# A change to a kernel

A Trainium2 kernel in raw Bass. Each change is traced through the code before it is run; then its result is given, and at the end why.

## The inputs

From the reference program:

~~~python
kernel_name = 'mk_flamingo_gated_d1_seqx_r4_21a56a'
~~~

The reference program's inputs, by name, type and shape:

~~~text
x: float32 [2, 1024, 256]
ctx_1024: float32 [2, 77, 256]
g_xattn: float32 [1]
g_ffn: float32 [1]
L0_xattn_Wq: float32 [256, 1024]
L0_xattn_Wkv: float32 [256, 2048]
L0_xattn_Wo: float32 [1024, 256]
L0_xattn_null_kv: float32 [2, 64]
L0_xattn_q_scale: float32 [64]
L0_xattn_k_scale: float32 [64]
L0_xattn_ln_in_g: float32 [256]
L0_xattn_ln_in_b: float32 [256]
L0_xattn_ln_ctx_g: float32 [256]
L0_xattn_ln_ctx_b: float32 [256]
L0_xattn_ln_out_g: float32 [256]
L0_xattn_ln_out_b: float32 [256]
L0_ffn_Wm: float32 [3072, 256]
L0_ffn_Wp: float32 [256, 3072]
L0_ffn_Wc1: float32 [64, 256]
L0_ffn_Wc2: float32 [3072, 64]
~~~

## The kernel

This version passes the check below. Parts that the changes do not touch are left out, as marked.

~~~python
from contextlib import ExitStack
import concourse.bass as bass
from concourse import mybir
F32 = mybir.dt.float32
F32R = mybir.dt.float32r
I32 = mybir.dt.int32
ALU = mybir.AluOpType
ACT = mybir.ActivationFunctionType
AX = mybir.AxisListType
P = 128
HEADS, HD = 16, 64
SCALE = 8.0
LN_EPS = 1e-5
NORM_EPS = 1e-12
R = 0.7
RSQRT_GUESS = float(0x5F3759DF)
SPREAD = 64
class Chain:
    def __init__(self, eng, sem):
        self.eng, self.sem, self.n = eng, sem, 0
    def put(self, instruction):
        self.n += 1
        instruction.then_inc(self.sem, 1)
    def do(self, instruction):
        self.put(instruction)
        self.eng.wait_ge(self.sem, self.n)
# ... lines 27 to 34 left out
def flamingo_block(nc, x, ctx_in, g_xattn, g_ffn, Wq, Wkv, Wo, null_kv, q_scale, k_scale,
                   ln_in_g, ln_in_b, ln_ctx_g, ln_ctx_b, ln_out_g, ln_out_b,
                   WmT, WpT, Wc1T, Wc2T, WqT, out):
    B, N, D = x.shape
    J = ctx_in.shape[1]
    KEYS = J + 1
    PACK = HEADS * KEYS
# ... lines 42 to 44 left out
    TILES = B * N // P
    TPB = TILES // B
    CT = 4
    CW = CT * P
    CH = TILES // CT
    CPB = CH // B
    DK = D // P
    FULL = WmT.shape[1]
    ITER = FULL // 3
    FT = ITER // P
    FTF = FULL // P
    HID = Wc1T.shape[1]
# ... lines 57 to 61 left out
    NEW_MAX = R * ITER * B
# ... lines 63 to 67 left out
    with es:
# ... lines 69 to 86 left out
        ident = place("ident", [P, P], F32)
        ones_b = place("ones_b", [P, P], F32)
        small = place("small", [P, SMALL], F32)
        part_i = place("part_i", [P, 1], I32)
        flag = place("flag", [1, 1], I32)
# ... lines 92 to 95 left out
        rT = place("rT", [HID, P], F32)
# ... lines 97 to 131 left out
        wm_raw = place("wm_raw", [P, DK, ITER], F32)
        wp_raw = place("wp_raw", [P, FT, D], F32)
# ... lines 134 to 147 left out
        Wmh = place("Wmh", [P, DK, ITER], F32R, o_a)
        Wml = place("Wml", [P, DK, ITER], F32R, o_a + DK * ITER * 4)
        assert 2 * DK * ITER * 4 <= 2 * AB
# ... lines 151 to 167 left out
        w_c2 = place("w_c2", [HID, FULL], F32, o_e)
        over = place("over", [P, FULL], F32, o_e + FULL * 4)
        assert 2 * FULL * 4 <= o_raw - o_e
        ck = place("ck", [P, FULL], F32, o_xn1)
        assert FULL * 4 <= QC * XN
        ps = es.enter_context(nc.psum_tensor("ps", [P, 8, 512], F32))
# ... lines 174 to 177 left out
        BC = (3, 4)
# ... lines 179 to 183 left out
        def cols(name, n):
            col[name] = slice(used[0], used[0] + n)
            used[0] += n
            return small[:, col[name]]
        XG = [(0, 4), (4, 8), (8, 12), (12, 16)]
        RG = [(0, 4), (4, 8), (8, 12), (12, 16)]
        gates = cols("gates", 2)
        tg = cols("tg", 2)
        par = cols("par", 14)
# ... lines 193 to 196 left out
        qk = cols("qk", 1)
        st_x = cols("st_x", 6 * (TILES - CT)).rearrange("p (k s) -> p k s", k=TILES - CT)
        mv_x = cols("mv_x", 2 * (TILES - CT)).rearrange("p (k s) -> p k s", k=TILES - CT)
        vr_x = cols("vr_x", 2 * (TILES - CT)).rearrange("p (s k) -> p s k", s=2)
        rs_all = cols("rs_all", B + TILES)
        nb_all = cols("nb_all", B + TILES)
        rs_x, nb_x = rs_all[:, B:], nb_all[:, B:]
        st_n = cols("st_n", 18).rearrange("p (n s) -> p n s", n=3)
        mv_n = cols("mv_n", 12).rearrange("p (q n s) -> p q n s", q=2, n=3)
        var_n = cols("var_n", 6).rearrange("p (q n) -> p q n", q=2)
        rs_n = cols("rs_n", 3 * (TILES + 3)).rearrange("p (t n) -> p t n", n=3)
        nb_n = cols("nb_n", 3 * (TILES + 3)).rearrange("p (t n) -> p t n", n=3)
        rt_n = cols("rt_n", 6).rearrange("p (q n) -> p q n", q=2)
        rs_f, nb_f = (a[:, 3:, 2] for a in (rs_n, nb_n))
        ss = cols("ss", TILES * HEADS)
        rq = cols("rq", TILES * HEADS)
        rqt = cols("rqt", CT * HEADS)
        den = cols("den", 2 * HEADS).rearrange("p (a h) -> p a h", a=2)
        rden = cols("rden", 2 * HEADS).rearrange("p (a h) -> p a h", a=2)
        kss = cols("kss", B * HEADS)[0:KEYS]
# ... lines 217 to 226 stand in the diff
            nbytes = 4
            for s in shape[1:]:
                nbytes *= s
            nbytes = (nbytes + 31) // 32 * 32
            g_at[0] += nbytes
            assert g_at[0] <= o_end, name
            return place(name, shape, dt, g_at[0] - nbytes)
        TOK = CH * CW
        gx = later("gx", [P, DK, TOK])
        gn = later("gn", [P, DK, TOK])
        ghm = later("ghm", [P, CH, CW])
        gwm = later("gwm", [P, DK, P])
        gwp = later("gwp", [P, D])
        grow = later("grow", [P, FULL])
        gtmp = later("gtmp", [P, FULL])
        geq = later("geq", [P, FULL])
        gidx = later("gidx", [P, FULL])
        gidx_i = later("gidx_i", [P, FULL], I32)
# ... lines 245 to 259 left out
        y_out = [sem(f"y_out{c}") for c in range(CH)]
# ... lines 261 to 268 left out
        pe_q, squared, ss_ready, rq_max, rq_guess, rq_ready = map(
            sem, ("pe_q", "squared", "ss_ready", "rq_max", "rq_guess", "rq_ready"))
# ... lines 271 to 277 left out
        filled, pe_par, z_first = sem("filled"), sem("pe_par"), sem("z_first")
        wm_hi, wm_lo, wp_hi, wp_lo = map(sem, ("wm_hi", "wm_lo", "wp_hi", "wp_lo"))
        zf_ready, pe_cT, xc_hi, xc_lo = map(sem, ("zf_ready", "pe_cT", "xc_hi", "xc_lo"))
        pe_h, h_hi, h_lo, pe_y, y_ready = map(sem, ("pe_h", "h_hi", "h_lo", "pe_y", "y_ready"))
# ... lines 282 to 287 left out
        search_pe, search_dve, ck_copied, flag_ready = map(
            sem, ("search_pe", "search_dve", "ck_copied", "flag_ready"))
        g_w, g_h, g_relu, g_y, g_add, g_small, g_pe, g_copy, g_iota, g_out, g_sum, g_z, g_turn = map(
            sem, ("g_w", "g_h", "g_relu", "g_y", "g_add", "g_small", "g_pe", "g_copy", "g_iota", "g_out", "g_sum",
# ... lines 292 to 295 left out
        g_out2 = [sem(f"g_out{c}") for c in range(CH)]
# ... lines 297 to 320 left out
        def general_dve(dve):
# ... lines 322 to 326 left out
            dve.wait_ge(g_iota, 3)
# ... lines 328 to 334 left out
            for t in range(TILES):
                dve.tensor_scalar(z[:, 0, :], resid[:, t, :], rs_f[:, t:t + 1], nb_f[:, t:t + 1],
                                  ALU.mult, ALU.add).then_inc(g_z, 1)
# ... lines 338 to 343 left out
            dve.sem_inc(g_y, CH)
            dve.sem_inc(g_relu, CH)
            dve.sem_inc(g_add, CH)
            K = 24 + 4 * B * FTF
            with dve.Fori(0, 3) as s:
                at = [2]
                def do(ins):
                    at[0] += 1
                    ins.then_inc(g_sum, 1)
                    dve.wait_ge(g_sum, s * K + at[0])
                do(dve.memset(gn[:, :, :], 0.0))
                dve.memset(gs[:, 30:31], 0.0)
                with dve.Fori(0, FTF) as j:
                    n0 = CH * (s * FTF + j)
                    for c in range(CH):
                        dve.wait_ge(g_y, n0 + CH + c + 1)
# ... lines 360 to 362 left out
                        dve.tensor_tensor(dst, dst, src, ALU.add).then_inc(g_add, 1)
                dve.wait_ge(g_add, CH * (s * FTF + FTF) + CH)
                do(dve.tensor_reduce(gp, gn[:, :, :].rearrange("p k (b t) -> p (k b) t", b=B), AX.X, ALU.add))
                dve.tensor_scalar(gp, gp, 1.0 / N, None, ALU.mult).then_inc(g_small, 1)
# ... lines 367 to 371 left out
                for b in range(B):
# ... lines 373 to 376 left out
                    with dve.Fori(0, FTF) as j:
# ... lines 378 to 381 left out
                        link(dve.tensor_scalar(gtmp[:, :], grow[:, :], mine, None, ALU.is_gt, ALU.add,
                                               accum_out=gs[:, 16:17]), 1)
# ... lines 384 to 406 left out
            for t in range(TILES):
# ... lines 408 to 410 left out
                dve.scalar_tensor_tensor(gout[:, t // CT % 2, t % CT, :], ps[:, t % 2, 0:D], tg[:, 1:2],
                                         resid[:, t, :], ALU.mult, ALU.add).then_inc(g_out, 1)
        @block.sync
        def _(sp):
# ... lines 415 to 438 left out
            sp.dma_start(wp_raw[:, :, :], wp_v[:, 0:FT, :]).then_inc(wm_in, 16)
            sp.dma_start(wm_raw[:, :, :], wm_v[:, :, 0:ITER]).then_inc(wm_in, 16)
            sp.wait_ge(pe_vw, TILES)
            sp.dma_start(w_c2[:, :], Wc2T).then_inc(wc_in, 16)
# ... lines 443 to 454 left out
            sp.wait_ge(flag_ready, 1)
            go = sp.value_load(flag[0:1, 0:1])
            with sp.If(go > 0):
                with sp.Fori(0, 3) as s:
                    with sp.Fori(0, FTF) as j:
                        sp.wait_ge(g_y, CH * (s * FTF + j) + CH)
# ... lines 461 to 470 left out
        def _(pool):
# ... lines 472 to 475 left out
            with nc.allow_non_contiguous_dma(reason="the null key for every head"):
                for b in range(B):
                    pool.dma_start(kn[J:KEYS, b, :].rearrange("o (h d) -> o h d", h=HEADS),
                                   null_kv[0:1, :].unsqueeze(1).to_broadcast([1, HEADS, HD])).then_inc(nullk_in, 16)
# ... lines 480 to 493 left out
            def add_attention(s):
# ... lines 495 to 499 left out
                pool.tensor_tensor(resid[:, s, :], resid[:, s, :], u[:, s % 2, :],
                                   ALU.add).then_inc(x1_ready, 1)
# ... lines 502 to 510 left out
            pool.iota(part_i[:, :], pattern=[[0, 1]], base=0, channel_multiplier=1).then_inc(g_iota, 1)
# ... lines 512 to 531 left out
            for t in range(9, TILES):
                pool.wait_ge(y_scaled, t - 8)
                pool.tensor_tensor(yo[:, t // CT % 2, t % CT, :], yo[:, t // CT % 2, t % CT, :], resid[:, t, :],
                                   ALU.add).then_inc(y_added, 1)
            pool.wait_ge(flag_ready, 1)
            go = pool.value_load(flag[0:1, 0:1])
            with pool.If(go > 0):
                pool.iota(gidx_i[:, :], pattern=[[1, FULL]], base=0, channel_multiplier=0).then_inc(g_iota, 1)
                pool.iota(gfid_i[:, :], pattern=[[P, FTF]], base=0, channel_multiplier=1).then_inc(g_iota, 1)
                pool.wait_ge(g_iota, 3)
# ... lines 542 to 544 left out
        def _(act):
# ... lines 546 to 610 left out
            def squares(i):
                act.wait_ge(pe_q, i + 1)
                if i:
                    act.wait_ge(ss_ready, i)
                b0 = QP[i][0]
                act.activation(sq[:, :], ps[:, b0:b0 + 2, :].rearrange("p b n -> p (b n)"),
                               ACT.Square).then_inc(squared, 1)
# ... lines 618 to 656 left out
            def probs_high(s, g):
                if s < 0:
                    return
                k0, k1 = PG[g]
                n = len(PG) * s + g
                act.wait_ge(pe_pT, n + 1)
                act.activation(ph[:, k0:k1, :],
                               ps[:, BT[n % 2], 0:P * (k1 - k0)].rearrange("p (m t) -> p m t", t=P),
                               ACT.Copy).then_inc(p_hi, 1)
            def ffn_in(f, k0=0, k1=CT):
                act.wait_ge(rs_ready, CT * f + k1 + 1)
                if f:
                    act.wait_ge(pe_cT, DK * f)
                else:
                    act.wait_ge(pe_xT, QC)
                for k in range(k0, k1):
                    s = CT * f + k
                    act.activation(z[:, k, :], resid[:, s, :], ACT.Identity, scale=rs_f[:, s:s + 1],
                                   bias=nb_f[:, s:s + 1]).then_inc(zf_ready, 1)
            def xc_high(f):
                for h in range(DK):
                    act.wait_ge(pe_cT, DK * f + h + 1)
                    act.activation(xch[f][:, h, :], ps[:, BCF[f][h], :], ACT.Copy).then_inc(xc_hi, 1)
            def hidden_high(n):
                f, j = n // FT, n % FT
                act.wait_ge(pe_h, n + 1)
                act.activation(hh[f][:, j, :], ps[:, hidden_bank(n), :], ACT.Relu,
                               accum_out=hs[:, j, f:f + 1]).then_inc(h_hi, 1)
            def wm_high(h):
                act.wait_ge(wm_in, 32)
                act.wait_ge(pe_scores, 3 * TPB)
                act.activation(Wmh[:, h, :], wm_raw[:, h, :], ACT.Copy).then_inc(wm_hi, 1)
            def wp_high(h):
                act.wait_ge(pe_q, TILES)
                act.activation(Wph[:, 4 * h:4 * h + 4, :], wp_raw[:, 4 * h:4 * h + 4, :], ACT.Copy).then_inc(wp_hi, 1)
# ... lines 692 to 704 left out
            squares(0)
            squares(1)
            key_blocks(0)
            key_blocks(1)
            squares(2)
# ... lines 710 to 712 left out
            squares(3)
# ... lines 714 to 718 left out
            squares(4)
            for n in range(6, 12):
                a_high(n)
            squares(5)
# ... lines 723 to 725 left out
            squares(6)
# ... lines 727 to 729 left out
            squares(7)
            for t in range(1, TILES):
                n = {9: 0, 10: 4, 13: 8, 14: 12}.get(t)
                probs_high(t - 1, 0)
                probs_high(t - 1, 1)
                exps(t)
                if t in TURN:
                    xn_high(TURN[t])
                if n is not None:
                    hidden_high(n)
# ... lines 740 to 746 stand in the diff
                if t == 9:
                    wp_high(0)
                if t >= 2:
# ... lines 750 to 761 stand in the diff
                if t >= 2:
# ... lines 763 to 770 stand in the diff
                    xc_high(1)
                if t == 14:
                    ffn_in(2)
# ... lines 774 to 783 stand in the diff
            ffn_in(3, 0, 2)
            hidden_high(2 * FT)
            ffn_in(3, 2, 3)
            hidden_high(2 * FT + 1)
            row_norms(t + 2)
            hidden_high(2 * FT + 2)
            ffn_in(3, 3, 4)
            for j in range(3, 6):
                hidden_high(2 * FT + j)
            xc_high(3)
# ... lines 794 to 797 left out
            act.wait_ge(h_lo, FT * CH)
            for n, bank in enumerate((0, 5, 3)):
                act.wait_ge(search_pe, 3 + n)
                act.activation(ck[:, ITER * n:ITER * n + ITER], ps[:, bank:bank + 2, :].rearrange("p b n -> p (b n)"),
                               ACT.Copy).then_inc(ck_copied, 1)
            act.wait_ge(tanh_done, 1)
            for t in range(9, TILES):
                if t == 12:
                    act.wait_ge(y_out[1], 16)
                act.wait_ge(pe_y, t + 1)
                act.activation(yo[:, t // CT % 2, t % CT, :], ps[:, y_bank(t), 0:D], ACT.Copy,
                               scale=tg[:, 1:2]).then_inc(y_scaled, 1)
            act.wait_ge(flag_ready, 1)
            go = act.value_load(flag[0:1, 0:1])
            with act.If(go > 0):
                with act.Fori(0, 3) as s:
                    with act.Fori(0, FTF) as j:
                        for c in range(CH):
                            act.wait_ge(g_h, CH * (s * FTF + j) + c + 1)
                            act.wait_ge(g_y, CH * (s * FTF + j) + CH)
                            act.sem_inc(held, 1)
                            act.activation(ghm[:, c, :], ps[:, c, :], ACT.Relu,
                                           scale=gmask[:, 0, c // CPB, bass.ds(j, 1)]).then_inc(g_relu, 1)
# ... lines 821 to 827 left out
        def _(dve):
            chain = Chain(dve, dve_chain)
            do, put = chain.do, chain.put
# ... lines 831 to 834 left out
            def variances_in(b0, n, ctx):
                if ctx:
                    put(dve.tensor_scalar(vr_x[0:J, 0, 0:B], mv_x[0:J, 0:B, 1], LN_EPS, None, ALU.add))
                do(dve.tensor_scalar(vr_x[:, 0, b0:b0 + n], mv_x[:, b0:b0 + n, 1], 1.0 + LN_EPS, LN_EPS * LN_EPS,
                                     ALU.mult, ALU.add))
            def first_norm():
                dve.memset(vr_x[:, :, 0:B], 1.0).then_inc(filled, 1)
                dve.memset(mv_x[:, 0:B, :], 0.0).then_inc(filled, 1)
                dve.wait_ge(filled, 2)
                dve.wait_ge(ctx_dma, 16)
                for b in range(B):
                    put(dve.bn_stats(st_x[0:J, b, :], cx[:, b, :]))
                dve.wait_ge(x_in[0], 16)
                for k in range(CT):
                    (put if k < CT - 1 else do)(dve.bn_stats(st_x[:, B + k, :], resid[:, k, :]))
                for b in range(B):
                    put(dve.bn_aggr(mv_x[0:J, b, :], st_x[0:J, b, :]))
                for k in range(CT):
                    (put if k < CT - 1 else do)(dve.bn_aggr(mv_x[:, B + k, :], st_x[:, B + k, :]))
# ... lines 854 to 858 left out
            def later_stats(g):
                t0, t1 = XG[g]
                dve.wait_ge(x_in[g], 16)
                for t in range(t0, t1):
                    put(dve.bn_stats(st_x[:, t - CT, :], resid[:, t, :]))
            def later_norm():
                n = TILES - CT
                dve.wait_ge(dve_chain, chain.n)
                for k in range(n):
                    (put if k < n - 1 else do)(dve.bn_aggr(mv_x[:, k, :], st_x[:, k, :]))
# ... lines 869 to 872 left out
            def context():
                for b in range(B):
                    dve.tensor_scalar(cz[:, b, :], cx[:, b, :], rs_all[0:J, b:b + 1], nb_all[0:J, b:b + 1],
                                      ALU.mult, ALU.add).then_inc(cz_ready, 1)
            def xn_whole(c):
# ... lines 878 to 881 left out
                for k in range(DK):
                    dve.tensor_scalar(xf[:, k, :], ps[:, XB[c], QW * k:QW * k + QW], in_gb[:, 0, k:k + 1],
                                      in_gb[:, 1, k:k + 1], ALU.mult, ALU.add).then_inc(xn_full, 1)
            def sum_squares(i):
                dve.wait_ge(squared, i + 1)
                dve.tensor_reduce(ss[:, HEADS * i:HEADS * i + HEADS], sq[:, :].rearrange("p (h d) -> p h d", d=HD),
                                  AX.X, ALU.add).then_inc(ss_ready, 1)
            def sums_max(r):
                t0, t1 = RG[r]
                dve.wait_ge(ss_ready, t1)
                v = ss[:, HEADS * t0:HEADS * t1]
                dve.tensor_scalar(v, v, NORM_EPS * NORM_EPS, None, ALU.max).then_inc(rq_max, 1)
            def query_norms(r):
# ... lines 895 to 899 left out
                dve.scalar_tensor_tensor(y, tt, 1.5, y, ALU.add, ALU.mult).then_inc(rq_ready, 1)
            def scale_scores(t, g):
                h0, n = SG[g]
                if g == 0:
                    dve.wait_ge(rq_ready, [i for i, (a, b) in enumerate(RG) if a <= t < b][0] + 1)
# ... lines 905 to 928 left out
            def variances(t):
                n0, n1 = norms(t)
                par = t % 2
                dve.tensor_scalar(var_n[:, par, n0:n1], mv_n[:, par, n0:n1, 1], LN_EPS, None,
                                  ALU.add).then_inc(var_ready, 1)
            def inverse_roots(t):
# ... lines 935 to 940 left out
                do(dve.scalar_tensor_tensor(y, tt, 1.5, y, ALU.add, ALU.mult))
                dve.scalar_tensor_tensor(nb_n[:, t, n0:n1], mv_n[:, par, n0:n1, 0], -1.0, y,
                                         ALU.mult, ALU.mult).then_inc(rs_ready, 1)
            def probs_low(s, g):
                if s < 0:
                    return
                k0, k1 = PG[g]
                n = len(PG) * s + g
                dve.wait_ge(p_hi, n + 1)
                dve.tensor_tensor(pl[:, k0:k1, :],
                                  ps[:, BT[n % 2], 0:P * (k1 - k0)].rearrange("p (m t) -> p m t", t=P),
                                  ph[:, k0:k1, :].bitcast(F32), ALU.subtract).then_inc(p_lo, 1)
            def xc_low(f):
                for h in range(DK):
                    dve.wait_ge(xc_hi, DK * f + h + 1)
                    dve.tensor_tensor(xcl[f][:, h, :], ps[:, BCF[f][h], :],
                                      xch[f][:, h, :].bitcast(F32), ALU.subtract).then_inc(xc_lo, 1)
            def context_turned():
                dve.wait_ge(pe_czT, 1)
                for k in range(DK):
                    dve.tensor_scalar(cT[:, k, :], ps[:, 5, B * J * k:B * J * k + B * J],
                                      cx_gb[:, 0, k:k + 1], cx_gb[:, 1, k:k + 1],
                                      ALU.mult, ALU.add).then_inc(cT_ready, 1)
            def null_values():
                dve.wait_ge(zeroed, 2)
                for s in range(2):
                    half = slice(HD * s, HD * s + HD)
                    at = P + KEYS * s + J
                    dve.tensor_copy(VB[half, :, :, at:at + 1].rearrange("p i b o -> p (i b) o"),
                                    nv[half, :].unsqueeze(1).to_broadcast([HD, PAIRS * B, 1])).then_inc(nullv_put, 1)
            def key_sums(b):
                dve.wait_ge(k_squared, b + 1)
                do(dve.tensor_reduce(
                    krt[:, HEADS * b:HEADS * b + HEADS], ksq[:, b, :].rearrange("p (h d) -> p h d", d=HD),
                    AX.X, ALU.add))
                if b == B - 1:
                    dve.tensor_scalar(kss, krt, NORM_EPS * NORM_EPS, None, ALU.max).then_inc(kss_ready, 1)
            def scale_keys():
# ... lines 979 to 981 left out
                do(dve.scalar_tensor_tensor(krk, krt, 1.5, krk, ALU.add, ALU.mult))
                for b in range(B):
                    kv = kn[:, b, :].rearrange("p (h d) -> p h d", d=HD)
                    dve.tensor_tensor(kv, kv, krk[:, HEADS * b:HEADS * b + HEADS].unsqueeze(2).to_broadcast(
                        [KEYS, HEADS, HD]), ALU.mult).then_inc(khat_ready, 1)
# ... lines 987 to 997 left out
            def hidden_low(n):
                f, j = n // FT, n % FT
                dve.wait_ge(h_hi, n + 1)
# ... lines 1001 to 1004 left out
                dve.tensor_tensor(Wml[:, h, :], wm_raw[:, h, :], Wmh[:, h, :].bitcast(F32),
                                  ALU.subtract).then_inc(wm_lo, 1)
            def add_ffn(t):
                f, k = t // CT, t % CT
                if f >= 2 and k == 0:
                    dve.wait_ge(y_out[f - 2], 16)
# ... lines 1011 to 1016 stand in the diff
            context_turned()
            xn_whole(0)
            for h in range(DK):
                dve.wait_ge(wq_hi, h + 1)
                dve.tensor_tensor(Wql[:, h, :], wq_raw[:, h, :], Wqh[:, h, :].bitcast(F32),
                                  ALU.subtract).then_inc(wq_lo, 1)
# ... lines 1023 to 1027 left out
            sum_squares(0)
            later_stats(1)
            later_stats(2)
            sum_squares(1)
            later_stats(3)
            later_norm()
            sum_squares(2)
            for n in range(3):
                a_low(n)
            sum_squares(3)
# ... lines 1038 to 1043 left out
            sum_squares(4)
            for n in range(6, 12):
                a_low(n)
            sum_squares(5)
            for n in range(len(VWJ)):
                values_low(n)
            sum_squares(6)
# ... lines 1051 to 1055 left out
            sum_squares(7)
            for t in range(1, TILES):
# ... lines 1058 to 1062 left out
                probs_low(t - 1, 0)
                probs_low(t - 1, 1)
# ... lines 1065 to 1069 left out
                probs_low(t - 1, 2)
                if y is not None:
                    add_ffn(y)
                if n is not None:
                    hidden_low(n + 1)
                if t in (7, 8):
                    wm_low(t - 7)
                if t >= 2:
# ... lines 1078 to 1110 stand in the diff
            stats(t, 2)
            variances(t)
            inverse_roots(t)
            add_ffn(7)
            for j in range(2):
                hidden_low(2 * FT + j)
            t += 1
            stats(t, 2)
            variances(t)
            hidden_low(2 * FT + 2)
            inverse_roots(t)
            for j in range(3, 6):
                hidden_low(2 * FT + j)
            xc_low(3)
            for j in range(6, FT):
# ... lines 1126 to 1169 stand in the diff
                general_dve(dve)
            with dve.Else():
                dve.nop()
        @block.tensor
        def _(pe):
            def three(dst, lh, ll, rh, rl, first, last):
                pe.matmul(dst, lh, rh, start=first, stop=False)
                pe.matmul(dst, lh, rl, start=False, stop=False)
                return pe.matmul(dst, ll, rh, start=False, stop=last)
            def turn_x(c):
# ... lines 1180 to 1185 left out
                elif c == 2:
                    pe.wait_ge(squared, 3)
                elif c == 4:
                    pe.wait_ge(a_lo, 11)
                elif c >= 5:
                    pe.wait_ge(squared, TPB + 2 * (c - 5))
                for h in range(DK):
                    for k in range(QT):
                        at = QW * h + P * k
                        mm = pe.transpose(ps[:, XB[c], at:at + P], z[:, (QT * c + k) % CT, P * h:P * h + P], ident[:, :])
                mm.then_inc(pe_xT, 1)
            def queries(i, halves=(0, 1)):
                c, k0 = i // QT, P * (i % QT)
                if 0 in halves:
# ... lines 1200 to 1204 left out
                    elif i == 1:
                        pe.wait_ge(k_copied, 4)
                    elif i == 2:
                        pe.wait_ge(squared, 2)
                    elif i == 3:
                        pe.wait_ge(kb_put, 4 * B)
                    elif i == 4:
                        pe.wait_ge(xn_full, DK * 4)
                    elif i == 5:
# ... lines 1214 to 1216 left out
                if 1 in halves and i in (8, 10, 12):
                    pe.wait_ge(xn_full, DK * (6 + (i - 8) // 2))
                for n in halves:
# ... lines 1220 to 1223 left out
                if 1 in halves:
                    mm.then_inc(pe_q, 1)
            def turn_parameters():
                pe.wait_ge(gb_in, 16 * 4)
                pe.wait_ge(par_in, 16 * 6)
                pe.transpose(ps[:, 7, 0:7], rows[0:7, 0:P], ident[0:7, 0:7])
                pe.transpose(ps[:, 7, 7:11], rows[0:4, P:2 * P], ident[0:4, 0:4]).then_inc(pe_par, 1)
            def context_turn():
                pe.wait_ge(cz_ready, B)
                for k in range(DK):
                    for b in range(B):
                        mm = pe.transpose(ps[:, 5, J * (B * k + b):J * (B * k + b) + J],
                                          cz[:, b, P * k:P * k + P], ident[0:J, 0:J])
# ... lines 1237 to 1245 left out
            def values():
                pe.wait_ge(wv_in, 16)
                for g, (i0, n) in enumerate(VG):
# ... lines 1249 to 1258 left out
            def key_turns(b):
                pe.wait_ge(khat_ready, b + 1)
                for i in range(PAIRS):
# ... lines 1262 to 1268 left out
                    pe.transpose(ps[:, KTB[b][i // 4], KEYS * (i % 4):KEYS * (i % 4) + KEYS],
                                 kn[:, b, P * i:P * i + P], ident[0:KEYS, 0:KEYS]).then_inc(pe_kT, 1)
# ... lines 1271 to 1286 left out
            def values_times_wo(n):
# ... lines 1288 to 1297 left out
                elif n >= 4:
                    pe.wait_ge(vw_lo, n - 3)
                for r in range(2):
                    lo, hi = P * (m + r), min(P * (m + r) + P, PACK)
                    pairs = [i for i in range(PAIRS) if PAIRW * i < hi and PAIRW * (i + 1) > lo]
                    for i in pairs:
                        at = P + lo - PAIRW * i
# ... lines 1305 to 1307 left out
            def scores(t, g):
                c, k0, b = t // QT, P * (t % QT), t // TPB
# ... lines 1310 to 1320 left out
            def attend(s, g):
                if s < 0:
                    return
                b = s // TPB
# ... lines 1325 to 1333 left out
            def turn_probs(s, g):
# ... lines 1335 to 1337 left out
                if g == 0:
# ... lines 1339 to 1342 left out
                    for f, after in enumerate((8, 12)):
# ... lines 1344 to 1348 left out
                for m in range(k0, k1):
                    mm = pe.transpose(ps[:, BT[n % 2], P * (m - k0):P * (m - k0) + P],
                                      E[:, s % 2, P * m:P * m + P], ident[:, :])
                mm.then_inc(pe_pT, 1)
            def turn_ffn_in(f, after):
# ... lines 1354 to 1356 left out
                elif f == 2:
# ... lines 1358 to 1360 left out
                for h in range(DK):
                    for k in range(CT):
                        mm = pe.transpose(ps[:, BCF[f][h], P * k:P * k + P], z[:, k, P * h:P * h + P], ident[:, :])
                    mm.then_inc(pe_cT, 1)
            def hidden_tile(n):
# ... lines 1366 to 1373 left out
                elif n in (8, 9, 16, 17):
                    pe.wait_ge(y_ready, {8: 3, 9: 4, 16: 5, 17: 6}[n])
                elif n in (18, 19):
                    pe.wait_ge(p_lo, 3 * TILES)
                else:
                    pe.wait_ge(h_lo, n - 1 if n < 16 else n - 3)
                for k in range(DK):
                    w = slice(P * j, P * j + P)
# ... lines 1382 to 1394 stand in the diff
                elif t == 7:
                    pe.wait_ge(xc_lo, DK * 3)
                elif t == 8:
# ... lines 1398 to 1410 stand in the diff
            turn_x(0)
            keys(0)
            turn_x(1)
            keys(1)
            values()
            queries(0)
# ... lines 1417 to 1438 left out
            for t in range(1, TILES):
# ... lines 1440 to 1447 left out
                if t <= TPB:
                    queries(TPB - 1 + t, (0,))
                elif n is not None:
                    hidden_tile(n)
                elif y is not None:
                    project(y)
# ... lines 1454 to 1459 left out
                if t <= TPB:
                    queries(TPB - 1 + t, (1,))
                elif n is not None:
                    hidden_tile(n + 2)
                    hidden_tile(n + 3)
                elif y is not None:
                    project(y + 1)
# ... lines 1467 to 1471 left out
            project(6)
            attend(t - 1, 0)
            turn_probs(t - 1, 2)
            attend(t - 1, 1)
            attend(t - 1, 2)
            project(7)
            for j in range(6):
                hidden_tile(2 * FT + j)
# ... lines 1480 to 1523 stand in the diff
                for t in range(TILES):
                    pe.wait_ge(g_z, 2 * t + 1)
                    for k in range(DK):
                        mm = pe.transpose(ps[:, t % 2, P * k:P * k + P], z[:, 0, P * k:P * k + P], ident[:, :])
                    mm.then_inc(g_turn, 1)
                with pe.Fori(0, 3) as s:
                    pe.wait_ge(g_small, s * G_SMALL + 1)
                    pe.sem_inc(held, 1)
                    with pe.Fori(0, FTF) as j:
                        n0 = CH * (s * FTF + j)
                        pe.wait_ge(g_w, (s * FTF + j) * 32 + 32)
                        pe.wait_ge(g_relu, n0 + CH)
                        for c in range(CH):
# ... lines 1537 to 1540 left out
                        for c in range(CH):
                            pe.wait_ge(g_relu, n0 + CH + c + 1)
                            pe.wait_ge(g_add, n0 + CH + c - 1)
# ... lines 1544 to 1553 left out
                    for b in range(B):
                        if b:
                            pe.wait_ge(g_small, s * G_SMALL + 3 + b)
                        for j in range(6):
                            mm = pe.matmul(ps[:, j, :], gr[:, b, :], w_c2[:, 512 * j:512 * j + 512],
# ... lines 1559 to 1562 left out
                        for j in range(FTF):
                            mm = pe.transpose(ps[:, 6, j:j + 1], grow[0:1, P * j:P * j + P], ident[0:1, 0:1])
# ... lines 1565 to 1568 left out
                for t in range(TILES):
                    if t >= 2:
                        pe.wait_ge(g_out, t - 1)
                    for k in range(DK):
                        mm = pe.transpose(ps[:, t % 2, P * k:P * k + P], gx[:, k, P * t:P * t + P], ident[:, :])
# ... lines 1574 to 1602 left out
~~~

## The check

Each version is built for the chip and then run in the instruction-level simulator with its race detector on. The run must end, and the outputs must be finite and agree with the reference within bounds. A version can fail by a data race, a semaphore race, a deadlock, NaN or inf, wrong values, a read of memory that it has not written, or a refusal by the build. The simulator fills memory that was never written with NaN and refuses most reads of bytes that still belong to an earlier tile. The race detector takes semaphore waits and drains, with what follows from them, as order. Queue order serves between TensorE's matmuls and transposes, except in the row-tile case below; on another engine it does not order a compute instruction's write after an earlier compute instruction's read, whatever the distance. It also counts as data races, when nothing orders them, two engines on one PSUM bank and 32-partition quadrant, reads included; two matmuls from different row tiles of one tiling mode into one bank and quadrant; and two Pool instructions in which different Q7 cores both read or both write the same 16 partitions, the cores being counted from each operand's start partition. A wait on an engine's compute instruction covers its earlier compute instructions. Most reads of SBUF or PSUM bytes last written under another tensor's name are refused, padding included.

## Change 1, to the kernel above

~~~diff
--- before.py
+++ after.py
@@ -217,10 +217,10 @@
         krk = cols("krk", B * HEADS)[0:KEYS]
         krt = cols("krt", B * HEADS)[0:KEYS]
         hs = cols("hs", FT * CH).rearrange("p (j c) -> p j c", j=FT)
-        hb = cols("hb", FT * B).rearrange("p (j b) -> p j b", j=FT)
         plT = cols("plT", DK * B).rearrange("p (k b) -> p k b", k=DK)
         srch = cols("srch", 16)
         cmax = cols("cmax", 3)
+        onec = cols("onec", 1)
         assert used[0] <= SMALL, used[0]
         g_at = [o_xn]
         def later(name, shape, dt=F32):
@@ -740,7 +740,12 @@
                 probs_high(t - 1, 2)
                 if n is not None:
                     hidden_high(n + 1)
+                if t == 8:
+                    ffn_in(0)
                 attention_out(t - 1)
+                if t == 8:
+                    squares(TPB - 1 + t)
+                    xc_high(0)
                 if t == 7:
                     wm_high(0)
                     wm_high(1)
@@ -750,12 +755,10 @@
                     row_norms(t)
                 if t in NORMS:
                     query_norms(NORMS[t])
-                if t <= TPB:
+                if t < TPB:
                     if t + 1 in TURN:
                         norm_x(TURN[t + 1])
                     squares(TPB - 1 + t)
-                if t == 8:
-                    xc_high(0)
                 if n is not None:
                     hidden_high(n + 2)
                     hidden_high(n + 3)
@@ -763,8 +766,6 @@
                     norm_out(t - 2)
                 if t == 9:
                     wp_high(1)
-                if t == 7:
-                    ffn_in(0)
                 if t == 11:
                     ffn_in(1)
                 if t == 12:
@@ -774,10 +775,11 @@
                 if t == 15:
                     xc_high(2)
             t = TILES
+            for g in range(2):
+                probs_high(t - 1, g)
             row_norms(t)
+            probs_high(t - 1, 2)
             norm_out(t - 2)
-            for g in range(3):
-                probs_high(t - 1, g)
             attention_out(t - 1)
             row_norms(t + 1)
             norm_out(t - 1)
@@ -1011,6 +1013,14 @@
                 dve.wait_ge(pe_y, t + 1)
                 dve.scalar_tensor_tensor(yo[:, f % 2, k, :], ps[:, y_bank(t), 0:D], tg[:, 1:2],
                                          resid[:, t, :], ALU.mult, ALU.add).then_inc(y_ready, 1)
+            def partition_ids():
+                pid, thr = srch[:, 3:4], srch[:, 4:5]
+                dve.memset(onec, 1.0).then_inc(filled, 1)
+                dve.wait_ge(g_iota, 1)
+                do(dve.tensor_copy(pid, part_i[:, :]))
+                do(dve.tensor_scalar(thr, pid, SPREAD - 0.5, -float(SPREAD), ALU.is_gt, ALU.mult))
+                do(dve.tensor_tensor(srch[:, 10:11], pid, thr, ALU.add))
+                do(dve.tensor_scalar(pid, srch[:, 10:11], 1.0, None, ALU.add))
             first_norm()
             context()
             parameters()
@@ -1078,33 +1088,36 @@
                     stats(t, 1)
                     stats(t, 2)
                     variances(t)
+                if t == TPB:
+                    sum_squares(TPB - 1 + t)
+                    dve.wait_ge(ss_ready, TILES)
+                    xc_low(0)
                 if t in NORMS:
                     sums_max(NORMS[t])
                 if t >= 2:
                     inverse_roots(t)
                 if t in NORMS:
                     query_norms(NORMS[t])
-                if t <= TPB:
+                if t < TPB:
                     sum_squares(TPB - 1 + t)
                 if n is not None:
                     hidden_low(n + 2)
                     hidden_low(n + 3)
                 if y is not None:
                     add_ffn(y + 1)
-                if t == 8:
-                    dve.wait_ge(ss_ready, TILES)
-                    xc_low(0)
                 if t == 12:
                     xc_low(1)
                 if t == 15:
                     xc_low(2)
+            partition_ids()
             t = TILES
+            for g in range(2):
+                probs_low(t - 1, g)
             stats(t, 1)
             stats(t, 2)
             variances(t)
             inverse_roots(t)
-            for g in range(3):
-                probs_low(t - 1, g)
+            probs_low(t - 1, 2)
             add_ffn(6)
             t += 1
             stats(t, 1)
@@ -1126,44 +1139,40 @@
                 hidden_low(2 * FT + j)
             for j in range(FT):
                 hidden_low(3 * FT + j)
-            dve.tensor_reduce(hb[:, :, :], hs[:, :, :].rearrange("p j (b c) -> p j b c", b=B), AX.X,
-                              ALU.add).then_inc(search_dve, 1)
+            bm, lo, w, pid, thr, cnt, ind, c_old, c_new, met = (srch[:, n:n + 1] for n in range(10))
+            pid_0, need = srch[:, 10:11], srch[:, 11:12]
             add_ffn(8)
-            bm, lo, w, pid, thr, cnt, ind, c_old, c_new, short = (srch[:, n:n + 1] for n in range(10))
             dve.wait_ge(search_pe, 1)
-            dve.tensor_scalar(plT[:, :, :].rearrange("p k b -> p (k b)"), ps[:, BC[0], 0:DK * B], 1.0 / N, None,
-                              ALU.mult).then_inc(search_dve, 1)
+            dve.tensor_tensor(plT[:, :, :], ps[:, BC[0]:BC[0] + DK, 0:CH:CPB], ps[:, BC[0]:BC[0] + DK, 1:CH:CPB], ALU.add).then_inc(search_dve, 1)
             dve.wait_ge(search_pe, 2)
             for b in range(B):
                 dve.tensor_scalar(rT[:, HD * b:HD * b + HD], ps[0:HID, BC[1], b:b + 1].to_broadcast([HID, HD]),
-                                  0.0, None, ALU.max).then_inc(search_dve, 1)
-            dve.wait_ge(g_iota, 1)
-            do(dve.tensor_copy(pid, part_i[:, :]))
-            do(dve.tensor_scalar(thr, pid, SPREAD - 0.5, -float(SPREAD), ALU.is_gt, ALU.mult))
-            do(dve.scalar_tensor_tensor(pid, pid, 1.0, thr, ALU.add, ALU.add))
-            for n in range(3):
-                dve.wait_ge(ck_copied, n + 1)
-                (put if n < 2 else do)(dve.tensor_reduce(cmax[:, n:n + 1], ck[:, ITER * n:ITER * n + ITER], AX.X, ALU.max,
-                                      apply_absolute_value=True))
+                                  1.0 / N, 0.0, ALU.mult, ALU.max).then_inc(search_dve, 1)
+            for n, bank in enumerate((0, 5, 3)):
+                dve.wait_ge(search_pe, 3 + n)
+                (put if n < 2 else do)(dve.tensor_reduce(cmax[:, n:n + 1], ps[:, bank:bank + 2, :].rearrange(
+                    "p b n -> p (b n)"), AX.X, ALU.max, apply_absolute_value=True))
             do(dve.tensor_reduce(bm, cmax, AX.X, ALU.max))
             put(dve.tensor_scalar(lo, bm, -1.01, -1e-30, ALU.mult, ALU.add))
             do(dve.tensor_scalar(w, bm, 2.02 / SPREAD, 2e-30 / SPREAD, ALU.mult, ALU.add))
-            for n in range(2):
-                do(dve.tensor_scalar(thr, pid, w, lo, ALU.mult, ALU.add))
-                do(dve.tensor_scalar(over[:, :], ck[:, :], thr, None, ALU.is_gt, ALU.add, accum_out=cnt))
-                dve.tensor_scalar(ind, cnt, ITER - 0.5, None, ALU.is_gt).then_inc(search_dve, 1)
-                dve.wait_ge(search_pe, 6 + n)
-                do(dve.tensor_scalar(lo, ps[:, BC[0], 0:1], w, lo, ALU.mult, ALU.add))
-                do(dve.tensor_scalar(w, w, 1.0 / SPREAD, None, ALU.mult))
-            put(dve.tensor_scalar(over[:, 0:ITER], ck[:, 0:ITER], lo, None, ALU.is_gt, ALU.add, accum_out=c_old))
-            do(dve.tensor_scalar(over[:, ITER:FULL], ck[:, ITER:FULL], lo, None, ALU.is_gt, ALU.add, accum_out=c_new))
+            do(dve.tensor_scalar(thr, pid, w, lo, ALU.mult, ALU.add))
+            dve.wait_ge(ck_copied, 3)
+            do(dve.tensor_scalar(over[:, :], ck[:, :], thr, None, ALU.is_gt, ALU.add, accum_out=cnt))
+            dve.tensor_scalar(ind, cnt, ITER - 0.5, None, ALU.is_gt).then_inc(search_dve, 1)
+            do(dve.tensor_scalar(bm, w, 1.0 / SPREAD, None, ALU.mult))
+            dve.wait_ge(search_pe, 6)
+            do(dve.tensor_scalar(lo, ps[:, BC[0], 0:1], w, lo, ALU.mult, ALU.add))
+            do(dve.tensor_scalar(thr, pid_0, bm, lo, ALU.mult, ALU.add))
+            put(dve.tensor_scalar(over[:, 0:ITER], ck[:, 0:ITER], thr, None, ALU.is_gt, ALU.add, accum_out=c_old))
+            do(dve.tensor_scalar(over[:, ITER:FULL], ck[:, ITER:FULL], thr, None, ALU.is_gt, ALU.add, accum_out=c_new))
             do(dve.tensor_tensor(cnt, c_old, c_new, ALU.add))
-            dve.tensor_scalar(short, cnt, ITER - 0.5, None, ALU.is_lt).then_inc(search_dve, 1)
+            dve.tensor_scalar(ind, cnt, ITER - 0.5, None, ALU.is_gt).then_inc(search_dve, 1)
+            dve.wait_ge(search_pe, 7)
+            do(dve.tensor_scalar(met, ps[:, BC[0], 0:1], pid, None, ALU.is_equal))
+            dve.tensor_tensor(c_new, c_new, met, ALU.mult).then_inc(search_dve, 1)
             dve.wait_ge(search_pe, 8)
-            do(dve.tensor_copy(srch[0:1, 10:12], ps[0:1, BC[1], 0:2]))
-            do(dve.tensor_scalar(srch[0:1, 12:13], srch[0:1, 11:12], float(FULL), srch[0:1, 10:11],
-                                 ALU.mult, ALU.add))
-            dve.tensor_scalar(flag[:, :], srch[0:1, 12:13], NEW_MAX, None, ALU.is_gt).then_inc(flag_ready, 1)
+            do(dve.tensor_scalar(need[0:1], ps[0:1, BC[1], 1:2], -float(FULL), float(FULL * B), ALU.mult, ALU.add))
+            dve.tensor_scalar(flag[:, :], ps[0:1, BC[1], 0:1], need[0:1], NEW_MAX, ALU.add, ALU.is_gt).then_inc(flag_ready, 1)
             dve.wait_ge(flag_ready, 1)
             go = dve.value_load(flag[0:1, 0:1])
             with dve.If(go > 0):
@@ -1382,13 +1391,17 @@
                     mm = three(ps[:, hidden_bank(n), :], Wmh[:, k, w], Wml[:, k, w],
                                xch[f][:, k, :], xcl[f][:, k, :], k == 0, k == DK - 1)
                 mm.then_inc(pe_h, 1)
-            def project(t):
+            def project(t, halves=(0, 1)):
                 f, k = t // CT, t % CT
-                if t == 0:
+                if 0 not in halves:
+                    pass
+                elif t == 0:
                     pe.wait_ge(wp_lo, 2)
                 if t < 6:
                     pe.wait_ge(h_lo, FT * f + FT)
-                if t in (2, 3, 5, 10):
+                if 0 not in halves:
+                    pass
+                elif t in (2, 3, 5, 10):
                     pe.wait_ge(y_ready, t - 1)
                 elif t > 10:
                     pe.wait_ge(y_scaled, t - 10)
@@ -1398,13 +1411,14 @@
                     pe.wait_ge(y_ready, 7)
                 elif t == 9:
                     pe.wait_ge(o_copied, TILES)
-                for j in range(FT):
+                for j in range(FT // 2 * halves[0], FT // 2 * (halves[-1] + 1)):
                     if t >= 8:
                         pe.wait_ge(h_lo, FT * f + j + 1)
                     w = slice(P * k, P * k + P)
                     mm = three(ps[:, y_bank(t), 0:D], hh[f][:, j, w], hl[f][:, j, w],
                                Wph[:, j, :], Wpl[:, j, :], j == 0, j == FT - 1)
-                mm.then_inc(pe_y, 1)
+                if 1 in halves:
+                    mm.then_inc(pe_y, 1)
             pe.wait_ge(consts, 1)
             turn_parameters()
             context_turn()
@@ -1480,44 +1494,49 @@
             turn_ffn_in(3, t)
             for j in range(6, FT):
                 hidden_tile(2 * FT + j)
+            def pooled_sums(j):
+                pe.wait_ge(h_hi, 3 * FT + j + 1)
+                for k in range(DK):
+                    mm = pe.matmul(ps[:, BC[k], 0:CH], wp_raw[:, j, P * k:P * k + P], hs[:, j, :],
+                                   start=j == 0, stop=j == FT - 1)
+                if j == FT - 1:
+                    mm.then_inc(search_pe, 1)
+            def candidates():
+                pe.wait_ge(search_dve, 1 + B)
+                for j, bank in enumerate((0, 1, 5, 6, 3, 4)):
+                    mm = pe.matmul(ps[:, bank, :], rT[:, :], w_c2[:, 512 * j:512 * j + 512], start=True, stop=True)
+                    if j % 2:
+                        mm.then_inc(search_pe, 1)
+            def count(n):
+                pe.wait_ge(search_dve, 2 + B + n)
+                pe.wait_ge(ck_copied, 3)
+                pe.matmul(ps[:, BC[0], 0:1], ones_b[:, :], srch[:, 6:7], start=True, stop=True).then_inc(search_pe, 1)
             for j in range(FT):
                 hidden_tile(3 * FT + j)
-            project(8)
+                if j >= 2:
+                    pooled_sums(j - 2)
+            project(8, (0,))
+            pooled_sums(FT - 2)
+            pooled_sums(FT - 1)
+            project(8, (1,))
             pe.wait_ge(search_dve, 1)
-            for k in range(DK):
-                for j in range(FT):
-                    mm = pe.matmul(ps[:, BC[0], B * k:B * k + B], wp_raw[:, j, P * k:P * k + P], hb[:, j, :],
-                                   start=j == 0, stop=j == FT - 1)
-            mm.then_inc(search_pe, 1)
-            pe.wait_ge(search_dve, 2)
             pe.wait_ge(wc_in, 32)
             for k in range(DK):
                 mm = pe.matmul(ps[0:HID, BC[1], 0:B], w_c1[:, k, :], plT[:, k, :], start=k == 0, stop=k == DK - 1)
             mm.then_inc(search_pe, 1)
-            pe.wait_ge(search_dve, 2 + B)
-            for j, bank in enumerate((0, 1, 5, 6, 3, 4)):
-                mm = pe.matmul(ps[:, bank, :], rT[:, :], w_c2[:, 512 * j:512 * j + 512], start=True, stop=True)
-                if j % 2:
-                    mm.then_inc(search_pe, 1)
-            project(9)
+            project(9, (0,))
+            candidates()
+            project(9, (1,))
             project(10)
             project(11)
-            for n in range(2):
-                if n == 0:
-                    project(12)
-                else:
-                    project(13)
-                    project(14)
-                pe.wait_ge(search_dve, 3 + B + n)
-                pe.wait_ge(ck_copied, 3)
-                pe.matmul(ps[:, BC[0], 0:1], ones_b[:, :], srch[:, 6:7], start=True, stop=True).then_inc(search_pe, 1)
+            count(0)
+            project(12)
+            project(13)
+            count(1)
+            project(14)
+            pe.wait_ge(search_dve, 4 + B)
+            pe.matmul(ps[0:1, BC[1], 0:2], onec[:, :], srch[:, 8:10], start=True, stop=True).then_inc(search_pe, 1)
             project(15)
-            pe.wait_ge(search_dve, 5 + B)
-            for n in range(2):
-                for h in range(B):
-                    mm = pe.matmul(ps[0:1, BC[1], n:n + 1], ident[:, HD * h:HD * h + 1], srch[:, 8 + n:9 + n],
-                                   start=h == 0, stop=h == B - 1)
-            mm.then_inc(search_pe, 1)
             pe.wait_ge(flag_ready, 1)
             go = pe.value_load(flag[0:1, 0:1])
             with pe.If(go > 0):
~~~

### Trace

**Step 1. Hunks in order.**
1. `hb` leaves `small`; `onec`, one column, joins.
2. ACT, t == 8: `ffn_in(0)` comes before `attention_out(7)`; `squares(15)` and `xc_high(0)` come right after it (z, sq, xch[0], BCF[0]).
3. ACT: `t <= TPB` becomes `t < TPB`; the old `xc_high(0)` and `ffn_in(0)` places go.
4. ACT tail: `probs_high(15, 0..1)`, `row_norms(16)`, `probs_high(15, 2)`, `norm_out(14)`.
5. DVE: `partition_ids()` is new (`srch` 3, 4, 10, `onec`, `filled`, `g_iota`).
6. DVE, t == 8: `sum_squares(15)` and `xc_low(0)` move before `inverse_roots(8)`; the tail order mirrors ACT.
7. DVE search: pooled sums are added from PSUM, `cmax` is reduced from PSUM, there is one refinement on `ck`, and a new flag formula.
8. PE: `project` gains halves; `pooled_sums`, `candidates`, `count` and a final [1, 2] matmul.

**Step 2. `onec` and `hb`.** `hb` had FT*B columns, so usage shrinks by at least FT*B - 1. The visible `hb` reads are all removed. `onec` is written by `dve.memset(onec, 1.0)` and read by PE after `pe.wait_ge(search_dve, 4 + B)`, a later DVE instruction's increment, which covers the memset.

**Step 3. ACT and DVE at t = 8.** Could the reorder starve a wait? `ffn_in(0)` needs `rs_ready` 5. DVE increments it once per `inverse_roots` from t = 2, so t = 2..6 supply 5 and t = 7 a sixth. `squares(15)` needs `ss_ready` 15, from `sum_squares(14)` at t = 7. DVE's `sum_squares(15)` then needs `squared` 16, which ACT raises before `row_norms(8)`. `xc_low(0)` waits for `xc_hi`, also raised before it. `inverse_roots(8)` comes after both. No cycle shows among printed lines; the PE lines that place `turn_ffn_in(0, ...)` are left out, as are the addresses of xch.

**Step 4. Tail at t = 16.** ACT gives `p_hi` for groups 0 and 1 first; DVE consumes them, then makes variances; ACT's `row_norms(16)` follows, then `probs_high(15, 2)`, and DVE takes group 2 after `inverse_roots(16)`. The two orders match. `norm_out(14)` still precedes `attention_out(15)`.

**Step 5. `partition_ids`.** For p = 70: `thr` is -64, `srch[10]` is 6, `pid` is 7. Each `do` waits before the next read. `g_iota` reaches 1 by Pool's `part_i` iota; the Pool lines before it are partly left out, so whether it could sit behind the attention loop is not visible.

**Step 6. `project` halves.** With FT = 8, as the `FT // 2` split and the n table imply, `(0,)` gives j = 0..3 and `(1,)` gives 4..7. Start falls at j = 0, stop at j = 7, and `pe_y` rises only with the second half. Splitting the group around `pooled_sums` is safe if the banks differ: pooled sums use banks 3 and 4, and `project(10)` waits for `y_ready` 9, which fits its sharing a bank with project(8). The body of `y_bank` is left out.

**Step 7. `pooled_sums`.** Trip j = 0 runs after `hidden_tile(26)` and waits for `h_hi` 25; j = 7 waits for 32 and raises `search_pe` to 1. `hs[:, j, :]` for all four chunks is then written. Each group owns its bank, so the start at j = 0 clears nothing of the other. `hidden_bank` is left out, so a clash with 3 or 4 cannot be excluded or shown.

**Step 8. `plT`.** `dve.tensor_tensor(plT[:, :, :], ps[:, BC[0]:BC[0] + DK, 0:CH:CPB], ps[:, BC[0]:BC[0] + DK, 1:CH:CPB], ALU.add)` pairs chunks 0+1 and 2+3, correct for CH = 4, B = 2. Are the operands legal? Both tensor inputs are PSUM. On its PSUM page the Trainium skill allows a VectorE instruction one tensor input from PSUM; a second is read as zeros with no error reported. So this is a real fault. A builder check for it is not shown. Its value reaches only the candidates and the flag, so a visible wrong output is not certain from it.

**Step 9. `cmax` from PSUM.** `candidates` writes banks 0, 1, then 5, 6, then 3, 4, raising `search_pe` to 3, 4, 5. DVE now runs, for `bank in (0, 5, 3)`, `dve.wait_ge(search_pe, 3 + n)` and `tensor_reduce(..., ps[:, bank:bank + 2, :])`. Who else touches those banks? ACT, unchanged, runs `act.wait_ge(search_pe, 3 + n)` and `act.activation(ck[...], ps[:, bank:bank + 2, :]...)`. Both cover all 128 partitions of the same two banks. The removed code had `dve.wait_ge(ck_copied, n + 1)` and read `ck` in SBUF, which kept the engines apart. The new `dve.wait_ge(ck_copied, 3)` comes only after all three reductions. ACT has no wait on DVE's reductions either; its `h_lo` wait is earlier. For n = 0, value 3 releases both engines onto banks 0 and 1.

The skill's PSUM page counts ScalarE-read with VectorE-read on one bank and quadrant as a collision, and the check counts reads too. Nothing closes this.

**Step 10. Remaining search.** `search_dve` runs 1 (plT), 3 (rT), 4 and 5 (the two `ind`), 6 (`c_new`); PE waits 1, 3, 4, 5, 6 match. `search_pe` runs 1, 2, 3..5, 6, 7, 8, matching the DVE waits. `count(0)` waits for `ck_copied` 3 before overwriting bank 3, and DVE's reduction precedes its `ind`. `srch[:, 8:10]` is `c_new` and `met`, and `need` is written before use.

**Step 11. Weighing.** The unordered ACT and DVE reads of banks 0 and 1 hold on every schedule, since no wait links them. The two-PSUM-input add could bring a refusal at build, but no printed rule says the builder tests it. The forecast is a data race from the PSUM bank conflict between ACT's copy into `ck` and DVE's maximum.

Verdict before the run: it fails with a data race (chance of passing: 4 in 100).

### Result

The version was refused by the build.

~~~text
AssertionError: tensor_tensor: in0 and in1 cannot both be in PSUM; an instruction reads at most one non-scalar input from PSUM (copy one to SBUF first)
  line 1619, in kernel: flamingo_block(nc, *args)
  line 829, in flamingo_block: @block.vector
  line 1146, in _: dve.tensor_tensor(plT[:, :, :], ps[:, BC[0]:BC[0] + DK, 0:CH:CPB], ps[:, BC[0]:BC[0] + DK, 1:CH:CPB], ALU.add).then_inc(search_dve, 1)
~~~

## Trying a fix

Step 8 found this: line 1146 names the `plT` `tensor_tensor`, whose in0 and in1 both come from `ps`. One `tensor_reduce` over each chunk pair needs one PSUM input. Step 9's ACT and DVE bank conflict stands too; `ck_copied` must order each `cmax` read.

~~~diff
--- before.py
+++ after.py
@@ -1144,5 +1144,6 @@
             add_ffn(8)
             dve.wait_ge(search_pe, 1)
-            dve.tensor_tensor(plT[:, :, :], ps[:, BC[0]:BC[0] + DK, 0:CH:CPB], ps[:, BC[0]:BC[0] + DK, 1:CH:CPB], ALU.add).then_inc(search_dve, 1)
+            dve.tensor_reduce(plT[:, :, :], ps[:, BC[0]:BC[0] + DK, 0:CH].rearrange("p k (b c) -> p k b c", b=B), AX.X,
+                              ALU.add).then_inc(search_dve, 1)
             dve.wait_ge(search_pe, 2)
             for b in range(B):
@@ -1150,5 +1151,5 @@
                                   1.0 / N, 0.0, ALU.mult, ALU.max).then_inc(search_dve, 1)
             for n, bank in enumerate((0, 5, 3)):
-                dve.wait_ge(search_pe, 3 + n)
+                dve.wait_ge(ck_copied, n + 1)
                 (put if n < 2 else do)(dve.tensor_reduce(cmax[:, n:n + 1], ps[:, bank:bank + 2, :].rearrange(
                     "p b n -> p (b n)"), AX.X, ALU.max, apply_absolute_value=True))
~~~

The reduction has one PSUM input, adds chunks 0+1 and 2+3, and keeps the one `search_dve` increment. Waiting for `ck_copied` n + 1 puts each DVE read after ACT's copy of the same banks, while ACT's next copy uses others; no cycle arises, as those copies need only PE. The main risk is a fault in left-out placements: `hidden_bank` against banks 3 and 4, or `xch[0]` and its neighbours at t = 8. Chance of passing: 80 in 100.

The patched version passed the check.

The pass confirms both edits together; neither was run alone, so the bank conflict and its cure rest on the code, and the patched version was not run on a chip. It cures the refusal. It gives up taking each maximum before or beside ACT's copy, and leaves `dve.wait_ge(ck_copied, 3)` redundant. The forecast's "those copies need only PE" is false: ACT first waits for `h_lo`, which DVE raises earlier, so no cycle arises. That no later `project` writes one of these banks before DVE's maximum has read it rests on the body of `y_bank`, which is left out, and on the pass.

## Why change 1 failed

A VectorE instruction may take at most one tensor input from PSUM. The rule is on the Trainium skill's PSUM page, and the build asserts it while the kernel function is traced, so no simulation ran. Before the change the chunk sums were formed from `hs` in SBUF by a `tensor_reduce` into `hb`, and the instruction that wrote `plT` had a single PSUM input.

The maximum falls under a second rule, which the refused build never reached: two engines may not access one PSUM bank and quadrant without an order between them, reads included.

On a chip. The build refuses this version, so no program exists and nothing reaches a chip.

The trace in hindsight. Step 8 found the faulty line and the rule, rightly called it "a real fault", then noted that a builder check "is not shown" and weighed only its effect on the values. The check lists "a refusal by the build" as a failure, and a refusal precedes any simulation. Step 11 set that aside for the bank conflict because "no printed rule says the builder tests it". An operand placement that the skill page forbids is visible from two arguments both starting `ps[`, with no run needed, so it should have ranked first.

Step 9 stands on the printed lines, but the refused build never tested it. In the patched version DVE still reads the maximum from PSUM, now behind `ck_copied`.

To carry over. When a change gives a VectorE instruction two tensor inputs or moves one of them, check that at most one is in PSUM, pointer scalars not counted, and rank such an operand fault before any race, because the build meets it first.
